# A change to a kernel

A Trainium2 kernel in raw Bass. Each change is traced through the code before it is run; then its result is given, and at the end why.

## The inputs

The reference program's inputs, by name, type and shape:

~~~text
x: float32 [4, 512, 512]
ctx_512: float32 [4, 512, 128]
mask_SxS2_bk1: bool [512, 512]
mask_BxS2_bf0: bool [4, 512]
L0_attn_W_qkv: float32 [512, 1536]
L0_attn_W_o: float32 [512, 512]
L0_xattn_Wq: float32 [128, 128]
L0_xattn_bq: float32 [128]
L0_xattn_Wk: float32 [128, 128]
L0_xattn_bk: float32 [128]
L0_ffn_rms_weight: float32 [512]
L0_ffn_router_w: float32 [512, 8]
L0_ffn_w_gate: float32 [8, 512, 256]
L0_ffn_w_up: float32 [8, 512, 256]
L0_ffn_w_down: float32 [8, 256, 512]
L0_ffn_sw_gate: float32 [512, 256]
L0_ffn_sw_up: float32 [512, 256]
L0_ffn_sw_down: float32 [256, 512]
~~~

## The kernel

This version passes the check below. Parts that the changes do not touch are left out, as marked.

~~~python
from contextlib import ExitStack
import numpy as np
import concourse.bass as bass
from concourse import mybir
F32 = mybir.dt.float32
F32R = mybir.dt.float32r
BF16 = mybir.dt.bfloat16
U8 = mybir.dt.uint8
ALU = mybir.AluOpType
ACT = mybir.ActivationFunctionType
AX_X = mybir.AxisListType.X
P = 128
B, S, D = 4, 512, 512
HEADS, HD = 16, 32
CTX = 128
NT = S // P
KT = D // P
GROUPS = 4
HPG = HEADS // GROUPS
E, FF = 8, 256
FT = FF // P
TILES = B * NT
TOP = 2
SLOT_TILES = (TOP * TILES * P + E * (P - 1)) // P
LN_EPS, RMS_EPS = 1e-5, 1e-6
ATT_SCALE = HD ** -0.5
X_SCALE = CTX ** -0.5
MASK = -1.5e38
LEAST = -1.0e37
MASKED = -1e30
ROW_ALIBI, ROW_MAX, ROW_END = 3 * HD, 3 * HD + 4, 3 * HD + 6
SM_PIECES = [(0, 0, 4), (1, 0, 2), (1, 2, 2)] + [(q, j, 1) for q in (2, 3) for j in range(HPG)]
N_SM = len(SM_PIECES) + 1
SM_GROUPS = ((0, 1, 2), (3, 4, 5), (6, 7, 8), (9, 10))
PROJ_PARTS = (range(0, KT // 2), range(KT // 2, KT))
ST_PIECES = ((0,), (1, 3), (2,))
N_ST = len(ST_PIECES) * HPG
P_AT = {0: 0, 1: 512, 3: 896, 2: 1024}
N_V, N_WO, N_CTX, N_PROJ, N_XT = NT, NT, 4, 2, NT
ZERO_PARTS = GROUPS
WK_START = N_XT + N_PROJ
WK_BEFORE = N_WO + N_CTX + GROUPS
WK_PER = N_V + GROUPS * N_PROJ + N_XT + WK_BEFORE
HI_PER = GROUPS * N_PROJ + N_XT
STACK_SP, STACK_POOL = 4 * HPG, 2 * HPG
def alibi_rows():
    slope = (2.0 ** (-8.0 / np.arange(1, HEADS + 1, dtype=np.float32))).astype(np.float32)
    hi = (slope.view(np.uint32) & np.uint32(0xFFFFF000)).view(np.float32)
    lo = slope - hi
    pos = np.arange(S, dtype=np.float32) - S // 2
    q = np.zeros((ROW_MAX - ROW_ALIBI, HEADS, S), np.float32)
    k = np.zeros((ROW_END - ROW_ALIBI, HEADS, S), np.float32)
    q[0], q[1], q[2], q[3] = hi[:, None], lo[:, None], pos, pos
    k[0], k[1], k[2], k[3] = pos, pos, -hi[:, None], -lo[:, None]
    k[4:] = 1.0
    return q, k
def raw(ap):
    return ap.bitcast(F32)
class Tick:
    def __init__(self, base=0):
        self.base, self.n = base, 0
    def up(self, k=1):
        self.n += k
        return self.base + self.n
    def now(self):
        return self.base + self.n
def nth(s, g):
    return s.b * (GROUPS // 2) + g // 2 + 1
class Step:
    def __init__(self, b, first=False, last=False, tail=False):
        self.b, self.first, self.last, self.tail = b, first, last, tail
        self.main = not tail
        self.before = not first
        self.wk_base = WK_START + b * WK_PER - (0 if first else WK_BEFORE) - (WK_START if tail else 0)
    def projects(self, g):
        return self.main and not (self.last and g == GROUPS - 1)
    def turns(self, g):
        return self.main and not self.last and g == GROUPS - 1
def over_batches(eng, body):
    body(Step(0, first=True))
    with eng.Fori(1, B - 1) as b:
        body(Step(b))
    body(Step(B - 1, last=True))
    body(Step(B, tail=True))
def attention_part(nc, io, x2_dram, mv_dram, slots_dram):
    with ExitStack() as st:
        sb = lambda name, shape, dt=F32: st.enter_context(nc.sbuf_tensor(name, shape, dt))
        banks = lambda name: [st.enter_context(nc.psum_tensor(f"{name}{i}", [P, 512], F32)) for i in range(2)]
        sem = lambda name: st.enter_context(nc.semaphore(name))
        pair = lambda name, shape: [sb(f"{name}_{p}", shape, F32R) for p in ("hi", "lo")]
        Wqk, Wv, Wo = pair("Wqk", [P, KT, 2 * D]), pair("Wv", [P, KT, D]), pair("Wo", [P, KT, D])
        XT = pair("XT", [P, KT, S])
        QS, KS = sb("QS", [P, 2, HPG, S], F32R), sb("KS", [P, 2, HPG, S], F32R)
        qT, kT = pair("qT", [P, S]), pair("kT", [P, S])
        V = sb("V", [P, NT, HEADS // 2, 3 * HD])
        PT = sb("PT", [P, 2, 1280])
        Yf, Sf = sb("Yf", [P, S]), sb("Sf", [P, S])
        Y = pair("Y", [P, GROUPS, S])
        NM = sb("NM", [P, HPG * NT])
        MT = pair("MT", [HPG * NT, P])
        XN = sb("XN", [P, 2, D])
        XL, XR = sb("XL", [P, NT, D]), sb("XR", [P, NT, D])
        Z, SC, AK = sb("Z", [P, D]), sb("SC", [P, D]), sb("AK", [P, D], BF16)
        CX = Z[:].rearrange("p (t c) -> p t c", t=NT)
        ctxT, qpT, kpT = sb("ctxT", [P, S]), sb("qpT", [P, S]), sb("kpT", [P, S])
        XW, XWT, bqk = sb("XW", [P, 2, P]), sb("XWT", [P, 2, P]), sb("bqk", [P, 2])
        AM, KM = sb("AM", [P, NT, S], BF16), sb("KM", [P, B, S], BF16)
        ident, identb = sb("ident", [P, P]), sb("identb", [P, P], BF16)
# ... lines 109 to 116 left out
        W_STAGE = [PT[:, :, :].rearrange("p a n -> p (a n)"), V[:, :, :, :].rearrange("p t m n -> p (t m n)")]
        AM_U8 = Yf[:].bitcast(U8).rearrange("p (t s) -> p t s", t=NT)
        KM_U8 = Sf[:].bitcast(U8).rearrange("p (t s) -> p t s", t=B)
        SM, ST, O, WK = banks("SM"), banks("ST"), banks("O"), banks("WK")
# ... lines 121 to 132 left out
        ones_ready = sem("ones_ready")
# ... lines 134 to 139 left out
        wk_ready, wk_free = sem("wk_ready"), sem("wk_free")
# ... lines 141 to 150 left out
            def tiles(dram, b):
                return dram[bass.ds(b, 1)].rearrange("o (t p) d -> p (o t) d", p=P)
# ... lines 153 to 168 left out
            def stack(wk_done, slot):
                sp.wait_ge(wk_free, wk_done)
                for j in range(HPG):
                    r = slice(HD * j, HD * j + HD)
                    sp.dma_start(raw(QS[0:HD, slot, j, :]), raw(qT[0][r, :])).then_inc(stack_in[slot], 16)
                    sp.dma_start(raw(QS[HD:2 * HD, slot, j, :]), raw(qT[0][r, :])).then_inc(stack_in[slot], 16)
                    sp.dma_start(raw(KS[0:HD, slot, j, :]), raw(kT[0][r, :])).then_inc(stack_in[slot], 16)
                    sp.dma_start(raw(KS[2 * HD:3 * HD, slot, j, :]), raw(kT[0][r, :])).then_inc(stack_in[slot], 16)
# ... lines 177 to 235 left out
            def rsqrt1(b):
                pool.wait_ge(stat1, b + 1)
                nc.gpsimd.tensor_tensor(rs1[:], rs1[:], mhalf[:], ALU.pow).then_inc(rs1_ready, 1)
            rsqrt1(0)
            def pause():
                if paused.n or not isinstance(paused.base, int) or paused.base:
                    pool.wait_ge(pool_s, paused.now())
                nc.gpsimd.tensor_tensor(idle[:, 0:1], mhalf[:, 0:1], mhalf[:, 0:1], ALU.mult).then_inc(pool_s, 1)
                paused.up()
            paused = Tick(0)
            def alibi(slot, heads):
                pool.dma_start(QS[ROW_ALIBI:ROW_MAX, slot, :, :], io["alq"][:, heads, :]).then_inc(alibi_in[slot], 16)
                pool.dma_start(KS[ROW_ALIBI:ROW_END, slot, :, :], io["alk"][:, heads, :]).then_inc(alibi_in[slot], 16)
            def stack(wk_done, slot):
                pool.wait_ge(wk_free, wk_done)
                pause()
                for j in range(HPG):
                    r = slice(HD * j, HD * j + HD)
                    pool.dma_start(raw(QS[2 * HD:3 * HD, slot, j, :]), raw(qT[1][r, :])).then_inc(stack_in2[slot], 16)
                    pool.dma_start(raw(KS[HD:2 * HD, slot, j, :]), raw(kT[1][r, :])).then_inc(stack_in2[slot], 16)
# ... lines 256 to 297 left out
        def _(pe):
            def three(out, pairs, start=True, stop=True):
                terms = [t for (ah, al), (bh, bl) in pairs for t in ((ah, bh), (ah, bl), (al, bh))]
                for i, (a, b) in enumerate(terms):
                    ins = nc.tensor.matmul(out, a, b, start=start and i == 0, stop=stop and i == len(terms) - 1,
                                           skip_group_check=True)
                return ins
            def item(wk, free=True):
                n = wk.up()
                if free:
                    pe.wait_ge(wk_free, n - 2)
                return WK[(wk.n - 1) % 2]
            def turn_x(wk, b, tiles, start=False):
                for t in tiles:
                    bank = item(wk, free=not (start and t < 2))
                    pe.wait_ge(xn_ready, b * NT + t + 1)
                    for k in range(KT):
                        ins = nc.tensor.transpose(bank[:, k * P:(k + 1) * P], XN[:, t % 2, k * P:(k + 1) * P], ident[:])
                    ins.then_inc(wk_ready, 1)
            def project(wk, g, i, ks=range(KT)):
                if g == 0 and i == 0:
                    pe.wait_ge(wk_free, wk.now())
                bank = item(wk) if ks[0] == 0 else WK[(wk.n - 1) % 2]
                c = slice(i * D + g * P, i * D + g * P + P)
                ins = three(bank[:], [((Wqk[0][:, k, c], Wqk[1][:, k, c]), (XT[0][:, k, :], XT[1][:, k, :])) for k in ks],
                            start=ks[0] == 0, stop=ks[-1] == KT - 1)
                if ks[-1] == KT - 1:
                    ins.then_inc(wk_ready, 1)
            def row_maxima(s, g, u, pieces):
                if pieces[0] == 0:
                    pe.wait_ge(stack_in[g % 2], nth(s, g) * STACK_SP * 16)
                    pe.wait_ge(stack_in2[g % 2], nth(s, g) * STACK_POOL * 16)
                    pe.wait_ge(alibi_in[g % 2], nth(s, g) * 2 * 16)
                for i in pieces:
                    q, j0, nj = SM_PIECES[i]
                    if not (s.first and g == 0 and i < 2):
                        pe.wait_ge(sm_free, u * N_SM + i - 1)
                    bank, w = SM[i % 2], (q + 1) * P
                    for n in range(nj):
                        nc.tensor.matmul(bank[:, n * w:(n + 1) * w], QS[0:ROW_MAX, g % 2, j0 + n, q * P:(q + 1) * P],
                                         KS[0:ROW_MAX, g % 2, j0 + n, 0:w], start=(n == 0), stop=False,
                                         skip_group_check=True)
                        ins = nc.tensor.matmul(bank[:, (n + 1) * w - P:(n + 1) * w], identb[:], causal[:],
                                               start=False, stop=True, skip_group_check=True)
                    ins.then_inc(sm_ready, 1)
            def turn_maxima(u):
                pe.wait_ge(sm_free, (u + 1) * N_SM - 1)
                nc.tensor.transpose(SM[(N_SM - 1) % 2][0:HPG * NT, 0:P], NM[:], ident[:]).then_inc(sm_ready, 1)
            def scores(s, g, u, j):
                for n, piece in enumerate(ST_PIECES):
# ... lines 348 to 360 left out
            def values(s, g, u, j):
# ... lines 362 to 365 left out
                if g == 0 and j == 0:
                    pe.wait_ge(wk_free, s.wk_base + N_V)
                    pe.wait_ge(ones_ready, 1)
                h = g * HPG + j
                a = HD * (h % 2)
# ... lines 371 to 381 left out
                project(wk, 0, i)
            def body(s):
                wk = Tick(s.wk_base)
                for g in range(GROUPS):
                    u = s.b * GROUPS + g
                    for n in range(len(SM_GROUPS) if s.main else 0):
                        row_maxima(s, g, u, SM_GROUPS[n])
                        if g == 0:
                            bank, c = item(wk), slice(n * P, (n + 1) * P)
                            three(bank[:], [((XT[0][:, k, c], XT[1][:, k, c]), (Wv[0][:, k, :], Wv[1][:, k, :]))
                                            for k in range(KT)]).then_inc(wk_ready, 1)
                        elif s.turns(g):
                            turn_x(wk, s.b + 1, (n,))
                        elif s.projects(g) and n < 3:
                            project(wk, g + 1, n // 2, PROJ_PARTS[n % 2])
                    if s.main:
                        turn_maxima(u)
                    if s.projects(g):
                        if g == 0 or s.turns(g):
                            project(wk, (g + 1) % GROUPS, 0)
# ... lines 402 to 409 left out
                    if g == 0 and s.before:
# ... lines 411 to 413 left out
                        for i in range(2):
                            ins = nc.tensor.transpose(bank[:, i * P:(i + 1) * P], XW[:, i, :], ident[:])
                        ins.then_inc(wk_ready, 1)
                        bank = item(wk)
                        pe.wait_ge(ctx_in, s.b * 16)
                        for t in range(NT):
                            ins = nc.tensor.transpose(bank[:, t * P:(t + 1) * P], CX[:, t, :], ident[:])
                        ins.then_inc(wk_ready, 1)
                        ctx_ready = wk.now()
                        pe.wait_ge(y_done, s.b * GROUPS)
# ... lines 424 to 454 left out
            def hi_x(wk):
                for t in range(NT):
                    act.wait_ge(wk_ready, wk.up())
                    nc.scalar.activation(XT[0][:, :, t * P:(t + 1) * P], WK[(wk.n - 1) % 2][:].rearrange(
                        "p (k n) -> p k n", k=KT), ACT.Copy).then_inc(hi_ready, 1)
            def hi_qk(wk, s=None, g=0):
                for i, (dst, scale) in enumerate(((qT[0], ATT_SCALE), (kT[0], 1.0))):
                    act.wait_ge(wk_ready, wk.up())
                    if i == 0 and s:
                        act.wait_ge(stack_in[g % 2], nth(s, g) * STACK_SP * 16)
                        act.wait_ge(stack_in2[g % 2], nth(s, g) * STACK_POOL * 16)
                    nc.scalar.activation(dst[:], WK[(wk.n - 1) % 2][:], ACT.Copy, scale=scale).then_inc(hi_ready, 1)
# ... lines 467 to 469 left out
            def exps(s, g, u, j):
                i = u * HPG + j
                for n, piece in enumerate(ST_PIECES):
                    m = j * len(ST_PIECES) + n
                    if n == 0 and not (s.first and g == 0 and j < 2):
                        act.wait_ge(o_ready, i - 1)
                    act.wait_ge(st_ready, u * N_ST + m + 1)
                    w = sum(S - kb * P for kb in piece)
                    at = P_AT[piece[0]]
                    nc.scalar.activation(PT[:, j % 2, at:at + w], ST[m % 2][:, 0:w], ACT.Exp).then_inc(p_ready, 1)
            def outputs(s, g, u, j):
                i, bank = u * HPG + j, O[j % 2]
                act.wait_ge(o_ready, i + 1)
                if j == 0 and not (s.first and g == 0):
                    act.wait_ge(y_done, u)
                r, odd = slice(j * HD, (j + 1) * HD), j % 2
                lower, upper = bank[0:HD, :], bank[HD:2 * HD, :]
                if s.first and g == 0 and j == 0:
                    act.wait_ge(mask_ready, B)
                nc.scalar.activation(Yf[r, :], upper if odd else lower, ACT.Copy)
                nc.scalar.activation(Sf[r, :], lower if odd else upper, ACT.Copy).then_inc(o_free, 1)
# ... lines 491 to 516 left out
        def _(dve):
            d = Tick(0)
            def pause():
                nc.vector.memset(idle[:, 1:2], 0.0)
            def statistics(b):
                dve.wait_ge(xl_in, (b + 1) * 16)
                for t in range(NT):
                    nc.vector.bn_stats(stats[:, t, :], XL[:, t, :]).then_inc(dv, 1)
                dve.wait_ge(dv, d.up(NT))
                pause()
                for t in range(NT):
                    nc.vector.bn_aggr(mv1[:, t, :], stats[:, t, :]).then_inc(dv, 1)
                dve.wait_ge(dv, d.up(NT))
                nc.vector.tensor_scalar(rs1[:], mv1[:, :, 1], LN_EPS, None, ALU.add).then_inc(stat1, 1)
            def normalise(b, t):
                nc.vector.tensor_scalar(XN[:, t % 2, :], XL[:, t, :], mv1[:, t, 0:1], rs1[:, t:t + 1],
                                        ALU.subtract, ALU.mult).then_inc(xn_ready, 1)
            def first_tiles(b):
                dve.wait_ge(rs1_ready, b + 1)
                normalise(b, 0)
                normalise(b, 1)
            def lo_x(wk, hi, b, tiles):
                for t in tiles:
                    dve.wait_ge(wk_ready, wk.up())
                    dve.wait_ge(hi_ready, hi.up())
                    c = slice(t * P, (t + 1) * P)
                    nc.vector.tensor_tensor(XT[1][:, :, c], WK[(wk.n - 1) % 2][:].rearrange("p (k n) -> p k n", k=KT),
                                            XT[0][:, :, c].bitcast(F32), ALU.subtract).then_inc(wk_free, 1)
                    if t + 2 < NT:
                        normalise(b, t + 2)
            def lo_qk(wk, hi):
                for i, (pr, scale) in enumerate(((qT, ATT_SCALE), (kT, 1.0))):
                    dve.wait_ge(wk_ready, wk.up())
                    dve.wait_ge(hi_ready, hi.up())
                    nc.vector.scalar_tensor_tensor(out=pr[1][:], in0=WK[(wk.n - 1) % 2][:], scalar=scale,
                                                   in1=pr[0][:].bitcast(F32), op0=ALU.mult,
                                                   op1=ALU.subtract).then_inc(wk_free, 1)
            statistics(0)
            for k in range(KT):
# ... lines 556 to 564 left out
            lo_qk(wk, hi)
            dve.wait_ge(am_in, 16)
            nc.vector.tensor_scalar(AM[:], AM_U8, MASK, None, ALU.mult).then_inc(sc_ready, 1)
            dve.wait_ge(km_in, 16 * B)
            for b in range(B):
                nc.vector.tensor_scalar(KM[:, b, :], KM_U8[:, b, :], MASK, None, ALU.mult).then_inc(mask_ready, 1)
            def maxima(s, g, u, pieces):
                for i in pieces:
                    q, j0, nj = SM_PIECES[i]
                    dve.wait_ge(sm_ready, u * N_SM + i + 1)
                    w = (q + 1) * P
                    c = slice(j0 * NT + q, (j0 + nj - 1) * NT + q + 1, NT)
                    nc.vector.tensor_reduce(NM[:, c], SM[i % 2][:, 0:nj * w].rearrange("p (j n) -> p j n", j=nj), AX_X,
                                            ALU.max, negate=True).then_inc(sm_free, 1)
            def split_maxima(s, g, u):
                dve.wait_ge(sm_ready, (u + 1) * N_SM)
                if g:
                    dve.wait_ge(mrow_in[(g - 1) % 2], nth(s, g - 1) * 2 * 16)
                elif not s.first:
                    dve.wait_ge(mrow_in[(g - 1) % 2], s.b * (GROUPS // 2) * 2 * 16)
                bank = SM[(N_SM - 1) % 2]
                nc.vector.tensor_copy(MT[0][:], bank[0:HPG * NT, 0:P]).then_inc(dv, 1)
                dve.wait_ge(dv, d.up())
                nc.vector.tensor_tensor(MT[1][:], bank[0:HPG * NT, 0:P], MT[0][:].bitcast(F32),
                                        ALU.subtract).then_inc(sm_free, 1)
            def finish_unit(u, g):
                dve.wait_ge(o_free, (u + 1) * HPG)
                nc.vector.reciprocal(Sf[:], Sf[:]).then_inc(dv, 1)
                dve.wait_ge(dv, d.up())
                nc.vector.tensor_tensor(Yf[:], Yf[:], Sf[:], ALU.mult).then_inc(dv, 1)
                dve.wait_ge(dv, d.up())
                nc.vector.tensor_copy(Y[0][:, g, :], Yf[:]).then_inc(dv, 1)
                dve.wait_ge(dv, d.up())
                nc.vector.tensor_tensor(Y[1][:, g, :], Yf[:], Y[0][:, g, :].bitcast(F32), ALU.subtract).then_inc(y_done, 1)
            def residual(wk, b):
                for t in range(NT):
                    dve.wait_ge(wk_ready, wk.up())
                    if t == 0:
                        dve.wait_ge(xr_in, (b + 1) * 16)
# ... lines 604 to 613 left out
            def turn_context(wk):
                dve.wait_ge(wk_ready, wk.up())
                nc.vector.tensor_copy(XWT[:], WK[(wk.n - 1) % 2][:, 0:2 * P].rearrange("p (a n) -> p a n", a=2)).then_inc(wk_free, 1)
                dve.wait_ge(wk_ready, wk.up())
                nc.vector.tensor_copy(ctxT[:], WK[(wk.n - 1) % 2][:]).then_inc(wk_free, 1)
            def context(wk):
                for i, dst in enumerate((qpT, kpT)):
                    dve.wait_ge(wk_ready, wk.up())
                    nc.vector.tensor_scalar(dst[:], WK[(wk.n - 1) % 2][:], bqk[:, i:i + 1], None, ALU.add).then_inc(wk_free, 1)
# ... lines 623 to 651 left out
            def body(s):
# ... lines 653 to 660 left out
                hi = Tick(HI_PER * s.b + WK_START)
                for g in range(GROUPS):
                    u = s.b * GROUPS + g
                    if s.turns(g):
                        first_tiles(s.b + 1)
                    for n in range(len(SM_GROUPS) if s.main else 0):
                        maxima(s, g, u, SM_GROUPS[n])
                        if g == 0:
                            dve.wait_ge(wk_ready, wk.up())
                            if s.first and n == 0:
                                dve.wait_ge(ones_ready, 1)
                            nc.vector.tensor_copy(V[:, n, :, :].rearrange("p m (c d) -> p m c d", c=3)[:, :, 0:3:2, :],
                                                  WK[(wk.n - 1) % 2][:].rearrange("p (m c d) -> p m c d", c=2, d=HD)
                                                  ).then_inc(wk_free, 1)
                        elif s.turns(g):
                            lo_x(wk, hi, s.b + 1, (n,))
                    if s.main:
                        split_maxima(s, g, u)
                    if s.projects(g):
                        lo_qk(wk, hi)
# ... lines 681 to 695 left out
            DV_PER = GROUPS * 3 + 2 * NT + 2 * NT + GROUPS + 3 * GROUPS
            start = d.base + d.n
            over_batches(dve, body)
def routing_constants():
    expert = np.arange(E, dtype=np.float32)
    full = np.arange(TILES, dtype=np.float32) * P
    before = (expert[None, :] < expert[:, None]).astype(np.float32)
    tile = np.arange(SLOT_TILES, dtype=np.float32)
    row = np.concatenate([expert, full, before.ravel(), tile])
    return np.ascontiguousarray(np.broadcast_to(row, (P, row.size)))
def router_and_shared(nc, io, x2_dram, mv_dram, slots_dram, HR, G, SL, EID, load_experts):
    with ExitStack() as st:
        sb = lambda name, shape, dt=F32: st.enter_context(nc.sbuf_tensor(name, shape, dt))
        bank = lambda name: st.enter_context(nc.psum_tensor(name, [P, 512], F32))
        sem = lambda name: st.enter_context(nc.semaphore(name))
        pair = lambda name, shape: [sb(f"{name}_{p}", shape, F32R) for p in ("hi", "lo")]
        WS, WSD, RW = pair("WS", [P, KT, 2 * FF]), pair("WSD", [P, FT, D]), pair("RW", [P, KT, E])
        HT = pair("HT", [P, KT, S])
        AT = pair("AT", [P, FT, S])
        XB = sb("XB", [P, NT, D])
        SG = sb("SG", [P, FT, S])
        rms = sb("rms_b", [P, D])
        RWf = sb("RWf", [P, KT, E])
        L = sb("L", [P, TILES, E])
        M8, I8, I8f = sb("M8", [P, TILES, E]), sb("I8", [P, TILES, E], mybir.dt.uint32), sb("I8f", [P, TILES, E])
        OH = [sb(f"OH{k}", [P, TILES, E]) for k in range(TOP)]
        OHb = sb("OHb", [P, TILES, E], BF16)
        RK, TMP = sb("RK", [P, TILES, E]), sb("TMP", [P, TILES, E])
# ... lines 724 to 731 left out
        ident, lower, ones = sb("ident2", [P, P]), sb("lower", [P, P], BF16), sb("ones2", [P, P], BF16)
# ... lines 733 to 735 left out
        WK = [bank(f"WKb{i}") for i in range(2)]
        GU = [bank(f"GUb{i}") for i in range(2 * FT)]
        LG = bank("LG")
        RB = bank("RB")
# ... lines 740 to 746 left out
        wk_ready, wk_free, hi_ready = sem("f_wk"), sem("f_wkf"), sem("f_hi")
# ... lines 748 to 750 left out
        scat = [sem(f"f_scat{b}") for b in range(B)]
        gu_ready, sg_ready, at0_ready, at_hi, at_ready = [sem(f"f_{n}") for n in ("gu", "sg", "at0", "at_hi", "at")]
        dv = sem("f_dv")
        block = st.enter_context(nc.Block())
        SPIECES = KT + FT
        ORDER = (B - 1,) + tuple(range(B - 1))
        def turned_at(n):
            return TILES + (n - 1) * 2 * NT
        def down_at(n):
            return TILES + n * 2 * NT + (NT if n < B - 1 else 0)
        @block.sync
        def _(sp):
            x2 = x2_dram.rearrange("b (t p) d -> b p t d", p=P)
            sp.dma_start(mv[:].rearrange("p (b t) c -> p b (t c)", b=B), mv_dram.rearrange("b p n -> p b n")).then_inc(mv_in, 16)
            sp.dma_start(HR[:, 0:NT, :], x2[0]).then_inc(x_in[0], 16)
            sp.dma_start(rms[:], io["rms"].rearrange("(a d) -> a d", a=1).broadcast_to([P, D])).then_inc(rms_in, 16)
            sp.dma_start(RWf[:], io["router"].rearrange("(k p) e -> p k e", p=P)).then_inc(rw_in, 16)
            for b in range(1, B):
                sp.dma_start(HR[:, b * NT:(b + 1) * NT, :], x2[b]).then_inc(x_in[b], 16)
            sp.dma_start(cst[:], io["cst"]).then_inc(c_in, 16)
            for k in range(SPIECES):
# ... lines 772 to 781 left out
            for n, b in enumerate(ORDER):
                for t in range(NT):
                    if n:
                        sp.wait_ge(wk_free, down_at(n - 1) + t + 1)
                    sp.dma_start(XB[:, t, :], x2[b][:, t, :]).then_inc(xb_in[t], 16)
                if n == 0:
                    load_experts(sp)
        @block.gpsimd
        def _(pool):
# ... lines 791 to 813 left out
            for b in ORDER:
                for t in range(b * NT, (b + 1) * NT):
                    for k in range(TOP):
                        pool.indirect_dma_start(out=slots_dram, out_offset=bass.IndirectOffsetOnAxis(ap=SL[k][:, t:t + 1], axis=0),
                                                in_=HR[:, t, :], in_offset=None).then_inc(scat[b], 16)
            for b in range(B):
                pool.wait_ge(scat[b], NT * TOP * 16)
        @block.tensor
        def _(pe):
            def three(out, pairs):
                terms = [t for (ah, al), (bh, bl) in pairs for t in ((ah, bh), (ah, bl), (al, bh))]
                for i, (a, b) in enumerate(terms):
                    ins = nc.tensor.matmul(out, a, b, start=(i == 0), stop=(i == len(terms) - 1))
                return ins
            pe.wait_ge(pc, 8)
            pe.wait_ge(w_lo, 1)
            def turn(i, at):
                pe.wait_ge(wk_free, at - 1)
                for k in range(KT):
                    ins = nc.tensor.transpose(WK[at % 2][:, k * P:(k + 1) * P], HR[:, i, k * P:(k + 1) * P], ident[:])
                ins.then_inc(wk_ready, 1)
            for i in range(TILES + 1):
                if i < TILES:
                    pe.wait_ge(h_ready, i + 1)
                    if i >= 2:
                        turn(i, i)
                    else:
                        for k in range(KT):
                            ins = nc.tensor.transpose(WK[i][:, k * P:(k + 1) * P], HR[:, i, k * P:(k + 1) * P], ident[:])
                        ins.then_inc(wk_ready, 1)
                if i:
                    pe.wait_ge(wk_free, i)
                    c = slice((i - 1) % NT * P, ((i - 1) % NT + 1) * P)
                    three(LG[:, (i - 1) * E:i * E], [((HT[0][:, k, c], HT[1][:, k, c]), (RW[0][:, k, :], RW[1][:, k, :]))
                                                     for k in range(KT)]).then_inc(lg_ready, 1)
            def ranks():
                pe.wait_ge(oh_ready, 1)
                nc.tensor.matmul(RB[:, 0:TILES * E], lower[:], OHb[:].rearrange("p t e -> p (t e)"), start=True, stop=False,
                                 skip_group_check=True)
                for t in range(TILES - 1):
                    n = TILES - 1 - t
                    nc.tensor.matmul(RB[:, (t + 1) * E:TILES * E].rearrange("p (t e) -> p t e", e=E), ones[:],
                                     OHb[:, t:t + 1, :].broadcast_to([P, n, E]), start=False, stop=(n == 1),
                                     skip_group_check=True)
                for t in range(TILES):
                    ins = nc.tensor.matmul(RB[:, TILES * E:(TILES + 1) * E], ones[:], OHb[:, t, :], start=(t == 0),
                                           stop=(t == TILES - 1), skip_group_check=True)
                ins.then_inc(rk_ready, 1)
            pe.wait_ge(w_lo, SPIECES + 1)
            for n, b in enumerate(ORDER):
                if n:
                    pe.wait_ge(wk_free, turned_at(n) + NT)
                for f in range(FT):
                    for i, c0 in enumerate((0, FF)):
                        if n:
                            pe.wait_ge(at0_ready, (n - 1) * FT + f + 1)
                        c = slice(c0 + f * P, c0 + (f + 1) * P)
                        three(GU[2 * f + i][:], [((WS[0][:, k, c], WS[1][:, k, c]), (HT[0][:, k, :], HT[1][:, k, :]))
                                                 for k in range(KT)]).then_inc(gu_ready, 1)
                if n == 0:
                    ranks()
                if n < B - 1:
                    for t in range(NT):
                        turn(ORDER[n + 1] * NT + t, turned_at(n + 1) + t)
                at = down_at(n)
                for t in range(NT):
                    pe.wait_ge(wk_free, at + t - 1)
                    if t == 0:
                        pe.wait_ge(at_ready, FT * (n + 1))
                    c = slice(t * P, (t + 1) * P)
                    three(WK[t % 2][:], [((AT[0][:, f, c], AT[1][:, f, c]), (WSD[0][:, f, :], WSD[1][:, f, :]))
                                         for f in range(FT)]).then_inc(wk_ready, 1)
        @block.scalar
        def _(act):
            act.wait_ge(rw_in, 16)
            nc.scalar.activation(RW[0][:], RWf[:], ACT.Copy).then_inc(w_hi, 1)
            def hi_w(k):
                act.wait_ge(w_in[k % 2], 32 * (k // 2 + 1) if k < KT else 32 * (KT // 2) + 16)
                dst = WS[0][:, k, :] if k < KT else WSD[0][:, k - KT, :]
                nc.scalar.activation(dst, SG[:, k % 2, :], ACT.Copy).then_inc(w_hi, 1)
            def hi_h(t, at):
                act.wait_ge(wk_ready, at + 1)
                nc.scalar.activation(HT[0][:, :, t * P:(t + 1) * P], WK[at % 2][:].rearrange("p (k n) -> p k n", k=KT),
                                     ACT.Copy).then_inc(hi_ready, 1)
            def scaled(i):
                act.wait_ge(h0_ready, i + 1)
                nc.scalar.activation(HR[:, i, :], HR[:, i, :], ACT.Copy, scale=rs[:, i:i + 1]).then_inc(h_ready, 1)
            act.wait_ge(rs_ready, 1)
            scaled(0)
            scaled(1)
            for i in range(TILES):
                if i >= NT:
                    act.wait_ge(lg_ready, i - NT + 1)
                hi_h(i % NT, i)
                if i + 2 < TILES:
                    scaled(i + 2)
                if i % 2 and i // 2 < SPIECES:
                    hi_w(i // 2)
            act.wait_ge(e2_in, 1)
            nc.scalar.activation(G[1][:], G[1][:], ACT.Exp).then_inc(e2_out, 1)
            for n in range(B):
                for f in range(FT):
                    act.wait_ge(gu_ready, (n * FT + f) * 2 + 1)
                    if n:
                        act.wait_ge(at_ready, (n - 1) * FT + f + 1)
                    nc.scalar.activation(SG[:, f, :], GU[2 * f][:], ACT.Silu).then_inc(sg_ready, 1)
                if n < B - 1:
                    act.wait_ge(gu_ready, (n + 1) * 2 * FT)
                    for t in range(NT):
                        hi_h(t, turned_at(n + 1) + t)
                for f in range(FT):
                    act.wait_ge(at0_ready, n * FT + f + 1)
                    if n and f == 0:
                        act.wait_ge(wk_ready, down_at(n - 1) + NT)
                    nc.scalar.activation(AT[0][:, f, :], SG[:, f, :], ACT.Copy).then_inc(at_hi, 1)
        @block.vector
        def _(dve):
            d = Tick(0)
            def lo_h(t, at, hi):
                dve.wait_ge(wk_ready, at + 1)
                dve.wait_ge(hi_ready, hi + 1)
                c = slice(t * P, (t + 1) * P)
                nc.vector.tensor_tensor(HT[1][:, :, c], WK[at % 2][:].rearrange("p (k n) -> p k n", k=KT),
                                        HT[0][:, :, c].bitcast(F32), ALU.subtract).then_inc(wk_free, 1)
            def lo_w(k):
                dve.wait_ge(w_hi, k + 2)
                pr, n = (WS, k) if k < KT else (WSD, k - KT)
                nc.vector.tensor_tensor(pr[1][:, n, :], SG[:, k % 2, :], pr[0][:, n, :].bitcast(F32), ALU.subtract).then_inc(w_lo, 1)
            def centred(i):
                if i % NT == 0:
                    dve.wait_ge(x_in[i // NT], 16)
                nc.vector.scalar_tensor_tensor(out=HR[:, i, :], in0=HR[:, i, :], scalar=mv[:, i, 0:1], in1=rms[:],
                                               op0=ALU.subtract, op1=ALU.mult).then_inc(h0_ready, 1)
# ... lines 947 to 949 left out
            dve.wait_ge(w_hi, 1)
            nc.vector.tensor_tensor(RW[1][:], RWf[:], RW[0][:].bitcast(F32), ALU.subtract).then_inc(w_lo, 1)
            for i in range(1, NT):
                centred(i)
# ... lines 954 to 959 left out
            dve.wait_ge(lg_ready, TILES)
            nc.vector.tensor_copy(L[:], LG[:, 0:TILES * E].rearrange("p (t e) -> p t e", e=E)).then_inc(dv, 1)
            dve.wait_ge(dv, d.up())
            for t in range(TILES):
                nc.vector.max(M8[:, t, :], L[:, t, :]).then_inc(dv, 1)
            dve.wait_ge(dv, d.up(TILES))
            for t in range(TILES):
# ... lines 967 to 1035 left out
def routed(nc, slots_dram, y_dram, WGU, WD, EID, w_in):
    with ExitStack() as st:
        sb = lambda name, shape, dt=F32: st.enter_context(nc.sbuf_tensor(name, shape, dt))
        banks = lambda name: [st.enter_context(nc.psum_tensor(f"{name}{i}", [P, 512], F32)) for i in range(2)]
        sem = lambda name: st.enter_context(nc.semaphore(name))
        XG, XT, YO = sb("XG", [P, 2, D]), sb("XTs", [P, 2, KT, P]), sb("YO", [P, 2, D])
        SGt, HH, HT = sb("SGt", [P, 2, FF]), sb("HH", [P, 2, FF]), sb("HTs", [P, 2, FT, P])
        ident = sb("ident3", [P, P])
        PX, PG, PH, PD = banks("PX"), banks("PG"), banks("PH"), banks("PD")
# ... lines 1045 to 1049 left out
        N = SLOT_TILES
        FIRST, PAIRS = 3, (N - 5) // 2
        LAST = FIRST + 2 * PAIRS
        rows = lambda dram, i: dram[bass.ds(i * P, P), :]
        def over_tiles(eng, step):
            for i in range(FIRST):
                step(i, i % 2)
            with eng.Fori(0, PAIRS) as p:
                step(FIRST + 2 * p, 1)
                step(FIRST + 1 + 2 * p, 0)
            for i in range(LAST, N + 1):
                step(i, i % 2)
# ... lines 1062 to 1065 left out
            def step(i, s):
                k = isinstance(i, int)
                if not (k and i < 1):
                    sp.wait_ge(yo_ready, i)
                    sp.dma_start(rows(y_dram, i - 1), YO[:, 1 - s, :]).then_inc(y_out[1 - s], 16)
                if not (k and i + 2 >= N):
                    sp.wait_ge(px_ready, i + 1)
                    sp.dma_start(XG[:, s, :], rows(slots_dram, i + 2)).then_inc(xg_in[s], 16)
# ... lines 1074 to 1077 left out
        def _(pool):
            nc.gpsimd.memset(ident[:], 0.0).then_inc(pc, 1)
            pool.wait_ge(pc, 1)
            nc.gpsimd.affine_select(out=ident[:], in_=ident[:], compare_op=ALU.not_equal, fill=1.0, base=0,
                                    pattern=[[-1, P]], channel_multiplier=1).then_inc(pc, 1)
        @block.tensor
        def _(pe):
            pe.wait_ge(pc, 2)
            pe.wait_ge(w_in, 16 * 3 * E)
            def turn(i, s, n_before):
                pe.wait_ge(xg_in[s], 16 * (n_before + 1))
                if not (isinstance(i, int) and i < 2):
                    pe.wait_ge(xt_ready, i - 1)
                for k in range(KT):
                    ins = nc.tensor.transpose(PX[s][:, k * P:(k + 1) * P], XG[:, s, k * P:(k + 1) * P], ident[:])
                ins.then_inc(px_ready, 1)
            turn(0, 0, 0)
            def step(i, s, e_before, of_parity):
# ... lines 1096 to 1099 left out
                    if not (k0 and i < 2):
                        pe.wait_ge(h_ready, i - 1)
                    for k in range(KT):
                        ins = nc.tensor.matmul(PG[s][:], XT[:, s, k, :], WGU[:, bass.ds(e, 1), k, :].rearrange("p o n -> p (o n)"),
                                               start=(k == 0), stop=(k == KT - 1))
                    ins.then_inc(gu_ready, 1)
                if not (k0 and i < 1):
                    pe.wait_ge(ht_ready, i)
                    if not (k0 and i < 3):
                        pe.wait_ge(yo_ready, i - 2)
                    for f in range(FT):
                        ins = nc.tensor.matmul(PD[1 - s][:], HT[:, 1 - s, f, :],
                                               WD[:, bass.ds(e_before, 1), f, :].rearrange("p o n -> p (o n)"),
                                               start=(f == 0), stop=(f == FT - 1))
                    ins.then_inc(pd_ready, 1)
                if not (k0 and i + 1 >= N):
                    turn(i + 1, 1 - s, of_parity)
                if not (k0 and i >= N):
                    pe.wait_ge(h_ready, i + 1)
                    for f in range(FT):
                        ins = nc.tensor.transpose(PH[s][:, f * P:(f + 1) * P], HH[:, s, f * P:(f + 1) * P], ident[:])
                    ins.then_inc(ph_ready, 1)
                return e
            def load(i):
                return nc.tensor.value_load(EID[0:1, i:i + 1] if isinstance(i, int) else EID[0:1, bass.ds(i, 1)],
                                            min_val=0, max_val=E - 1)
# ... lines 1126 to 1135 left out
        def _(act):
            def turned(i, s):
                act.wait_ge(px_ready, i + 1)
                if not (isinstance(i, int) and i < 2):
                    act.wait_ge(gu_ready, i - 1)
                nc.scalar.activation(XT[:, s, :, :], PX[s][:].rearrange("p (k n) -> p k n", k=KT), ACT.Copy).then_inc(xt_ready, 1)
            turned(0, 0)
            def step(i, s):
                k = isinstance(i, int)
                if not (k and i >= N):
                    act.wait_ge(gu_ready, i + 1)
                    if not (k and i < 2):
                        act.wait_ge(h_ready, i - 1)
                    nc.scalar.activation(SGt[:, s, :], PG[s][:, 0:FF], ACT.Silu).then_inc(sg_ready, 1)
                if not (k and i + 1 >= N):
                    turned(i + 1, 1 - s)
# ... lines 1152 to 1178 left out
def combine(nc, y_dram, out, ACC, G, SL):
    R = 4
    with ExitStack() as st:
        Y = [st.enter_context(nc.sbuf_tensor(f"Yc{k}", [P, R, D], F32)) for k in range(TOP)]
        y_in = [[st.enter_context(nc.semaphore(f"c_in{k}{r}")) for r in range(R)] for k in range(TOP)]
        a, done, o = [st.enter_context(nc.semaphore(f"c_{n}")) for n in ("a", "done", "o")]
        block = st.enter_context(nc.Block())
        @block.gpsimd
        def _(pool):
            for t in range(TILES):
                if t >= R:
                    pool.wait_ge(done, t - R + 1)
                for k in range(TOP):
                    pool.indirect_dma_start(out=Y[k][:, t % R, :], out_offset=None, in_=y_dram,
                                            in_offset=bass.IndirectOffsetOnAxis(ap=SL[k][:, t:t + 1], axis=0)
                                            ).then_inc(y_in[k][t % R], 16)
        @block.vector
        def _(dve):
            for t in range(TILES):
                for k in range(TOP):
                    dve.wait_ge(y_in[k][t % R], 16 * (t // R + 1))
                    if k:
                        dve.wait_ge(a, t + 1)
                    nc.vector.scalar_tensor_tensor(out=ACC[:, t, :], in0=Y[k][:, t % R, :], scalar=G[k][:, t:t + 1],
                                                   in1=ACC[:, t, :], op0=ALU.mult, op1=ALU.add).then_inc(done if k else a, 1)
        @block.sync
        def _(sp):
            ov = out.rearrange("b (t p) d -> (b t) p d", p=P)
            for t in range(TILES):
                sp.wait_ge(done, t + 1)
                sp.dma_start(ov[t], ACC[:, t, :]).then_inc(o, 16)
            sp.wait_ge(o, 16 * TILES)
def build(nc, io, out):
    x2 = nc.dram_tensor("x2_dram", [B, S, D], F32, kind="Internal").ap()
    slots = nc.dram_tensor("slots_dram", [SLOT_TILES * P, D], F32, kind="Internal").ap()
    y = nc.dram_tensor("y_dram", [SLOT_TILES * P, D], F32, kind="Internal").ap()
    mv = nc.dram_tensor("mv_dram", [B, P, NT * 2], F32, kind="Internal").ap()
    attention_part(nc, io, x2, mv, slots)
    with ExitStack() as st:
        sb = lambda name, shape, dt=F32: st.enter_context(nc.sbuf_tensor(name, shape, dt))
        HR = sb("HR", [P, TILES, D])
        G = [sb(f"G{k}", [P, TILES]) for k in range(TOP)]
        SL = [sb(f"SL{k}", [P, TILES], mybir.dt.int32) for k in range(TOP)]
        EID = sb("EID", [P, SLOT_TILES], mybir.dt.int32)
        WGU, WD = sb("WGU", [P, E, KT, 2 * FF]), sb("WDn", [P, E, FT, D])
        w_in = st.enter_context(nc.semaphore("exp_w_in"))
        def load_experts(sp):
            for e in range(E):
                sp.dma_start(WGU[:, e, :, 0:FF], io["wg"][e].rearrange("(k p) f -> p k f", p=P)).then_inc(w_in, 16)
                sp.dma_start(WGU[:, e, :, FF:2 * FF], io["wu"][e].rearrange("(k p) f -> p k f", p=P)).then_inc(w_in, 16)
                sp.dma_start(WD[:, e, :, :], io["wd"][e].rearrange("(f p) d -> p f d", p=P)).then_inc(w_in, 16)
# ... lines 1230 to 1232 left out
NAMES = {"x": "x", "ctx_512": "ctx", "mask_SxS2_bk1": "am", "mask_BxS2_bf0": "km", "L0_attn_W_qkv": "wqkv",
# ... lines 1234 to 1237 left out
def extra():
    return {"cst": routing_constants()}
def kernel(**inputs):
    import concourse.bacc as bacc
    from concourse.bass_utils import run_bass_kernel_spmd
    nc = bacc.Bacc("TRN2", target_bir_lowering=False, num_devices=1)
    alibi_q, alibi_k = alibi_rows()
    arrays = {NAMES[name]: np.ascontiguousarray(a) for name, a in inputs.items()}
    arrays.update(alq=alibi_q, alk=alibi_k, cst=routing_constants())
    io = {n: nc.dram_tensor(n, a.shape, mybir.dt.from_np(a.dtype), kind="ExternalInput").ap() for n, a in arrays.items()}
    out = nc.dram_tensor("out", (B, S, D), F32, kind="ExternalOutput").ap()
    build(nc, io, out)
    result = run_bass_kernel_spmd(nc, [arrays], core_ids=[0])
    return result.results[0]["out"]
~~~

## The check

Each version is built for the chip and then run in the instruction-level simulator with its race detector on. The run must end, and the outputs must be finite and agree with the reference within bounds. A version can fail by a data race, a semaphore race, a deadlock, NaN or inf, wrong values, a read of memory that it has not written, or a refusal by the build. The simulator fills memory that was never written with NaN and refuses most reads of bytes that still belong to an earlier tile.

## Change 1, to the kernel above

~~~diff
--- before.py
+++ after.py
@@ -323,6 +323,10 @@
                             start=ks[0] == 0, stop=ks[-1] == KT - 1)
                 if ks[-1] == KT - 1:
                     ins.then_inc(wk_ready, 1)
+            def token_values(wk, t):
+                bank, c = item(wk), slice(t * P, (t + 1) * P)
+                three(bank[:], [((XT[0][:, k, c], XT[1][:, k, c]), (Wv[0][:, k, :], Wv[1][:, k, :]))
+                                for k in range(KT)]).then_inc(wk_ready, 1)
             def row_maxima(s, g, u, pieces):
                 if pieces[0] == 0:
                     pe.wait_ge(stack_in[g % 2], nth(s, g) * STACK_SP * 16)
@@ -385,14 +389,15 @@
                 for g in range(GROUPS):
                     u = s.b * GROUPS + g
                     for n in range(len(SM_GROUPS) if s.main else 0):
+                        if s.first and g == 0 and n == 0:
+                            for t in range(NT):
+                                token_values(wk, t)
                         row_maxima(s, g, u, SM_GROUPS[n])
-                        if g == 0:
-                            bank, c = item(wk), slice(n * P, (n + 1) * P)
-                            three(bank[:], [((XT[0][:, k, c], XT[1][:, k, c]), (Wv[0][:, k, :], Wv[1][:, k, :]))
-                                            for k in range(KT)]).then_inc(wk_ready, 1)
+                        if g == 0 and not s.first:
+                            token_values(wk, n)
                         elif s.turns(g):
                             turn_x(wk, s.b + 1, (n,))
-                        elif s.projects(g) and n < 3:
+                        elif g and s.projects(g) and n < 3:
                             project(wk, g + 1, n // 2, PROJ_PARTS[n % 2])
                     if s.main:
                         turn_maxima(u)
@@ -568,6 +573,11 @@
             dve.wait_ge(km_in, 16 * B)
             for b in range(B):
                 nc.vector.tensor_scalar(KM[:, b, :], KM_U8[:, b, :], MASK, None, ALU.mult).then_inc(mask_ready, 1)
+            def token_values(wk, t):
+                dve.wait_ge(wk_ready, wk.up())
+                nc.vector.tensor_copy(V[:, t, :, :].rearrange("p m (c d) -> p m c d", c=3)[:, :, 0:3:2, :],
+                                      WK[(wk.n - 1) % 2][:].rearrange("p (m c d) -> p m c d", c=2, d=HD)
+                                      ).then_inc(wk_free, 1)
             def maxima(s, g, u, pieces):
                 for i in pieces:
                     q, j0, nj = SM_PIECES[i]
@@ -664,14 +674,13 @@
                     if s.turns(g):
                         first_tiles(s.b + 1)
                     for n in range(len(SM_GROUPS) if s.main else 0):
+                        if s.first and g == 0 and n == 0:
+                            dve.wait_ge(ones_ready, 1)
+                            for t in range(NT):
+                                token_values(wk, t)
                         maxima(s, g, u, SM_GROUPS[n])
-                        if g == 0:
-                            dve.wait_ge(wk_ready, wk.up())
-                            if s.first and n == 0:
-                                dve.wait_ge(ones_ready, 1)
-                            nc.vector.tensor_copy(V[:, n, :, :].rearrange("p m (c d) -> p m c d", c=3)[:, :, 0:3:2, :],
-                                                  WK[(wk.n - 1) % 2][:].rearrange("p (m c d) -> p m c d", c=2, d=HD)
-                                                  ).then_inc(wk_free, 1)
+                        if g == 0 and not s.first:
+                            token_values(wk, n)
                         elif s.turns(g):
                             lo_x(wk, hi, s.b + 1, (n,))
                     if s.main:
@@ -754,6 +763,9 @@
         block = st.enter_context(nc.Block())
         SPIECES = KT + FT
         ORDER = (B - 1,) + tuple(range(B - 1))
+        RING, LAG = 2 * FT, 2
+        def work_bank(at):
+            return GU[at % RING] if at < TILES else WK[at % 2]
         def turned_at(n):
             return TILES + (n - 1) * 2 * NT
         def down_at(n):
@@ -828,23 +840,21 @@
             pe.wait_ge(pc, 8)
             pe.wait_ge(w_lo, 1)
             def turn(i, at):
-                pe.wait_ge(wk_free, at - 1)
+                bank = work_bank(at)
                 for k in range(KT):
-                    ins = nc.tensor.transpose(WK[at % 2][:, k * P:(k + 1) * P], HR[:, i, k * P:(k + 1) * P], ident[:])
+                    ins = nc.tensor.transpose(bank[:, k * P:(k + 1) * P], HR[:, i, k * P:(k + 1) * P], ident[:])
                 ins.then_inc(wk_ready, 1)
-            for i in range(TILES + 1):
+            for i in range(TILES + LAG):
                 if i < TILES:
                     pe.wait_ge(h_ready, i + 1)
-                    if i >= 2:
-                        turn(i, i)
-                    else:
-                        for k in range(KT):
-                            ins = nc.tensor.transpose(WK[i][:, k * P:(k + 1) * P], HR[:, i, k * P:(k + 1) * P], ident[:])
-                        ins.then_inc(wk_ready, 1)
-                if i:
-                    pe.wait_ge(wk_free, i)
-                    c = slice((i - 1) % NT * P, ((i - 1) % NT + 1) * P)
-                    three(LG[:, (i - 1) * E:i * E], [((HT[0][:, k, c], HT[1][:, k, c]), (RW[0][:, k, :], RW[1][:, k, :]))
+                    if i >= RING:
+                        pe.wait_ge(wk_free, i - RING + 1)
+                    turn(i, i)
+                if i >= LAG:
+                    j = i - LAG
+                    pe.wait_ge(wk_free, j + 1)
+                    c = slice(j % NT * P, (j % NT + 1) * P)
+                    three(LG[:, j * E:(j + 1) * E], [((HT[0][:, k, c], HT[1][:, k, c]), (RW[0][:, k, :], RW[1][:, k, :]))
                                                      for k in range(KT)]).then_inc(lg_ready, 1)
             def ranks():
                 pe.wait_ge(oh_ready, 1)
@@ -874,6 +884,7 @@
                     ranks()
                 if n < B - 1:
                     for t in range(NT):
+                        pe.wait_ge(wk_free, max(turned_at(n + 1) + t - 1, TILES))
                         turn(ORDER[n + 1] * NT + t, turned_at(n + 1) + t)
                 at = down_at(n)
                 for t in range(NT):
@@ -893,20 +904,20 @@
                 nc.scalar.activation(dst, SG[:, k % 2, :], ACT.Copy).then_inc(w_hi, 1)
             def hi_h(t, at):
                 act.wait_ge(wk_ready, at + 1)
-                nc.scalar.activation(HT[0][:, :, t * P:(t + 1) * P], WK[at % 2][:].rearrange("p (k n) -> p k n", k=KT),
+                nc.scalar.activation(HT[0][:, :, t * P:(t + 1) * P], work_bank(at)[:].rearrange("p (k n) -> p k n", k=KT),
                                      ACT.Copy).then_inc(hi_ready, 1)
             def scaled(i):
                 act.wait_ge(h0_ready, i + 1)
                 nc.scalar.activation(HR[:, i, :], HR[:, i, :], ACT.Copy, scale=rs[:, i:i + 1]).then_inc(h_ready, 1)
             act.wait_ge(rs_ready, 1)
-            scaled(0)
-            scaled(1)
+            for i in range(3):
+                scaled(i)
             for i in range(TILES):
                 if i >= NT:
                     act.wait_ge(lg_ready, i - NT + 1)
                 hi_h(i % NT, i)
-                if i + 2 < TILES:
-                    scaled(i + 2)
+                if i + 3 < TILES:
+                    scaled(i + 3)
                 if i % 2 and i // 2 < SPIECES:
                     hi_w(i // 2)
             act.wait_ge(e2_in, 1)
@@ -933,7 +944,7 @@
                 dve.wait_ge(wk_ready, at + 1)
                 dve.wait_ge(hi_ready, hi + 1)
                 c = slice(t * P, (t + 1) * P)
-                nc.vector.tensor_tensor(HT[1][:, :, c], WK[at % 2][:].rearrange("p (k n) -> p k n", k=KT),
+                nc.vector.tensor_tensor(HT[1][:, :, c], work_bank(at)[:].rearrange("p (k n) -> p k n", k=KT),
                                         HT[0][:, :, c].bitcast(F32), ALU.subtract).then_inc(wk_free, 1)
             def lo_w(k):
                 dve.wait_ge(w_hi, k + 2)
@@ -1103,6 +1114,8 @@
                         ins = nc.tensor.matmul(PG[s][:], XT[:, s, k, :], WGU[:, bass.ds(e, 1), k, :].rearrange("p o n -> p (o n)"),
                                                start=(k == 0), stop=(k == KT - 1))
                     ins.then_inc(gu_ready, 1)
+                if not (k0 and i + 1 >= N):
+                    turn(i + 1, 1 - s, of_parity)
                 if not (k0 and i < 1):
                     pe.wait_ge(ht_ready, i)
                     if not (k0 and i < 3):
@@ -1112,8 +1125,6 @@
                                                WD[:, bass.ds(e_before, 1), f, :].rearrange("p o n -> p (o n)"),
                                                start=(f == 0), stop=(f == FT - 1))
                     ins.then_inc(pd_ready, 1)
-                if not (k0 and i + 1 >= N):
-                    turn(i + 1, 1 - s, of_parity)
                 if not (k0 and i >= N):
                     pe.wait_ge(h_ready, i + 1)
                     for f in range(FT):
~~~

### Trace

1. The diff, hunk by hunk.
   - Attention PE: a helper `token_values` is added. For `s.first`, g=0, n=0 the four V products (banks `WK`, operands `XT`, `Wv`) run before `row_maxima`. The `elif` gains `g and`.
   - Attention DVE: a matching helper. In the first step the `ones_ready` wait and four copies into `V` precede `maxima`.
   - Router: `RING, LAG = 4, 2`. `work_bank(at)` gives `GU[at % 4]` below 16 and `WK[at % 2]` otherwise.
   - Router PE: the `wk_free` wait leaves `turn`, logits trail by 2, and the later turns get their own wait.
   - Router ACT: `scaled` runs three ahead, and `hi_h` reads `work_bank`.
   - Router DVE: `lo_h` reads `work_bank`.
   - `routed` PE: `turn(i + 1, ...)` moves before the `PD` matmuls.

2. Attention counts. WK_START = 4+2 = 6. Items 7, 8, 9, 10 use WK[0], WK[1], WK[0], WK[1] and wait `wk_free` >= 5, 6, 7, 8. Values 5 and 6 come from `lo_qk(wk, hi)` before `body`. Values 7 and 8 come from DVE `token_values` 0 and 1. Is the DVE stuck before them? It passes `am_in`, `km_in` and `ones_ready`, then needs only `wk_ready` 7. None of the printed ones waits for a row maximum. So PE and DVE agree in order and number: four items, then the projection of group 1 takes 11 and 12, as before.

3. Do branches double or drop an item? First step, g=0: `g == 0 and not s.first` is false, `s.turns(0)` is false because it needs g == 3, and `g and` stops the `project` arm. Without that guard, project parts would have been added. Step(b), b >= 1, g=0: one `token_values(wk, n)` per n on both engines, after the maxima. For g=3 in the first step, `turn_x` and `lo_x` still match. Closed.

4. Are the inputs of the earlier products written? For `XT`, `project` with g=0, i=0 waits `wk_free` >= 4, all four `lo_x`. For `Wv`, the loader and the DVE's `for k in range(KT)` body are left out. The printed DVE has no further weight subtraction between `lo_qk` and `maxima`, so any DVE work on `Wv[1]` lies before the increment to 5 that token item 7 waits for. ACT's and Pool's share and the PE's own weight wait before `project(wk, 0, i)` are unseen. Formerly item 7 came behind `sm_free` waits, which add DVE progress past `lo_qk`, only mask work and maxima. Nothing printed shows a hole.

5. `V` as staging memory: `W_STAGE[1]` aliases V. The DVE's first write to V was after `dve.wait_ge(ones_ready, 1)` and still is. Could `ones_ready` depend on maxima of group 0? Its increment is left out. The old wait stood after the DVE's `maxima` of group n=0, so a dependency on those three maxima would be newly circular, but no printed line has one. The readers in `values` keep `wk_free` >= wk_base+4 = 10 and `ones_ready`. `stack` on SP and Pool keys on counts that come no later than before. Open only as far as unseen text.

6. Router ring, PE. i=0..3 turn into GU[0..3], no wait, first use of these banks in the block. At i=2: h_ready 3, turn(2), then j=0 with wk_free >= 1. At i=4: wk_free >= 1, GU[0], last used by tile 0. `lo_h` increments only after `hi_ready`, so both readers are finished. At i=10: wk_free >= 7, GU[2], tile 6, freed by the 7th increment. At i=15: wk_free >= 12, tile 11. i=16, 17: j=14, 15 with wk_free >= 15, 16. Every reuse is covered, and a bank is never touched by PE and a reader together.

7. HT slices. ACT `hi_h(i % NT, i)` waits lg_ready >= i-3, which is logit i-4, issued in PE iteration i-2. That iteration needs h_ready i-1. For i=4: PE iteration 2 needs h_ready 3, given by `scaled(2)` before the ACT loop. For i=10: iteration 8 needs h_ready 9, and ACT has issued `scaled` up to 12. The turn of i needs h_ready i+1, `scaled(i)`, done at ACT iteration i-3. DVE's write to HT[1] follows `hi_ready`, so logit i-4 is behind it too. No cycle here.

8. Does `scaled` running one further ahead starve? `scaled(2)` needs h0_ready 3; the printed `for i in range(1, NT): centred(i)` covers tiles up to 3, behind only `w_hi` 1, ACT's first instruction. ACT iteration i runs `scaled(i + 3)`, needing `centred(i+3)`. The DVE loop of lines 954 to 959 is left out. With four tiles centred in advance and one more per trip, `centred(i+3)` falls in DVE trip i-1, which needs `hi_h(i-1)`, already issued. `lo_w(k)` needs `hi_w(k)` of ACT trip 2k+1, after `scaled(2k+4)`, centred in DVE trip 2k, so that ordering closes also. The printed text admits no cycle, though the loop itself is unseen.

9. GU handed to the experts. The n=0 products write GU[0..3] with no wait of their own. PE is past wk_free >= 16 (j=15), so tiles 12..15 were read out of these banks. HT holds tiles 12..15 and ORDER[0] = 3, right. The first product starts with `start=(i == 0)`; in the Trainium skill's PSUM page such a matmul clears the bank's bits over the quadrants written and overwrites, so transposed data cannot leak into the sums.

10. Later turns. turned_at(1)=16: waits max(15,16)=16, 16, 17, 18. at=18 reuses WK[0] of at=16, freed by the 17th increment. turned_at(2)=24: waits 23..26; at 22 was the last in WK[0], freed at 23. down_at(0)=20 waits 19, 20, 21, 22. All are at least at-1. ACT and DVE with at >= 16 get `WK[at % 2]`, the same bank as PE.

11. `routed`. In step i the turn of tile i+1 waits `xg_in[1-s]` and xt_ready >= i (from i+1 >= 2), which covers PX[1-s]'s tile i-1. Can it now block something it depends on? The load of row i+1 is issued in SP step i-1, after yo_ready i-1 and px_ready i. yo_ready i-1 needs the PD product of tile i-2, issued in PE step i-1, already past. px_ready i is the turn of tile i-1. ACT's `turned(i-1)` needs only gu_ready i-2... correction: for `turned(i-1)` the wait is gu_ready >= i-2, PG of tiles up to i-3, past as well. First: i=0 turns tile 1 without waiting for xt. Middle i=20: load 21 needs yo_ready 19, PD of 18 at step 19. Last: i=38+ style ends are guarded by `i + 1 >= N`, unchanged. `of_parity` is passed unchanged, and XG reuse follows px_ready. The YO evacuation is left out, but its count for tile i-2 cannot need PD of i-1 by any printed wait.

12. Operands: transposes into GU are fp32 [P, 512] in one bank, same form as into WK. The ACT and DVE reads take one PSUM input each. Legal, and no SBUF growth.

13. Weighing. Every bank reuse and count traced closes. The riskiest new access is the PE transpose into GU[i % 4] followed by expert products there, closed by `pe.wait_ge(wk_free, i - RING + 1)` and `pe.wait_ge(wk_free, j + 1)` reaching 16. Residual doubt lies in left-out lines: the source of `ones_ready`, the weight wait for `Wv` and the router's DVE loop. The forecast is a pass.

Verdict before the run: it passes the check (chance of passing: 87 in 100).

### Result

The version passed the check.

## Why change 1 passed

A near version deadlocked:

~~~text
DeadlockException: Deadlock detected!
simulate(): machine quiescent with 49 timeline(s) still parked — deadlock:
  core 0 I-1045: parked on SemWait { wait: SyncWait { sync_type: semaphore, id: 133, ant_name: Some("wk_free"), wait_mode: sem_ge_imm, wait_value: Some(13), wait_reg: None }, receive_overhead_ns: 29 }
  core 0 I-1065: parked on DeviceA
~~~

From that version to this one:

~~~diff
--- before.py
+++ after.py
@@ -398,5 +398,5 @@
                         elif s.turns(g):
                             turn_x(wk, s.b + 1, (n,))
-                        elif s.projects(g) and n < 3:
+                        elif g and s.projects(g) and n < 3:
                             project(wk, g + 1, n // 2, PROJ_PARTS[n % 2])
                     if s.main:
~~~

The easiest place to break is the first step's group 0. With the four value products moved ahead of the loop's pieces, `if g == 0 and not s.first:` is false there, so control falls to the later arms. `elif g and s.projects(g) and n < 3:` stops them.

Without `g and`, n = 0 and 1 run `project(wk, 1, 0, ...)` as item 11, and n = 2 opens item 12 with a half projection that never increments `wk_ready`. The regular `project(wk, (g + 1) % GROUPS, 0)` then takes item 13. Its partner, likely in the left-out lines, takes 14.

In group 1 the next item is 15, so `item` waits `wk_free` >= 13. The DVE reaches only 12: four `lo_x`, two `lo_qk`, four values, two more `lo_qk`. It is likely held in `maxima` for n = 1, whose `sm_ready` PE would raise after that wait.

The message prints `wk_free` with wait value 13, which fits; it does not print the DVE's side. The rule comes from the code: each `item` advances the count by one and, but for the first two, waits for n - 2, so every item needs one `wk_free` increment. In the passing version PE and DVE both count 7 to 10 for values and 11 and 12 for the projection.

The trace in hindsight. The forecast was right. Step 3 decided it: "Without that guard, project parts would have been added"; it did not follow them to the deadlock. Step 2's counts recompute: waits 5, 6, 7, 8, then items 11 and 12.

Step 4 is false in "item 7 came behind `sm_free` waits": there was one, for piece 2, `sm_free` >= 1, since pieces 0 and 1 skip it in the first step.

Steps 4, 5 and 8 rest partly on left-out lines: the `Wv` loading, the source of `ones_ready`, and the router's DVE loop, where one centred tile per trip was a guess. Step 8's "behind only `w_hi` 1" cannot be shown, as lines just before are left out. The pass settles these doubts for the simulator only; a chip was not run.

To carry over. When an `if g == 0` arm is narrowed by a further condition, check which later `elif` now catches the excluded case, and recount the items against the other engine's `wk_free` increments.
